# A change to a kernel

A Trainium2 kernel in raw Bass. Each change is traced through the code before it is run; then its result is given, and at the end why.

## The inputs

From the reference program:

~~~python
kernel_name = 'mk_adj_resnorm_d2_adj_r2_7e97f9'
_drawn_inputs = setup_inputs
def setup_inputs(seed: int=0):
    np.random.seed(seed)
    _w = jnp.asarray
    def _rec_inputs():
        import jax
        import jax.numpy as jnp
        _gk = jax.random.key(seed)
        x = -0.000929 + 1 * jax.random.normal(jax.random.fold_in(_gk, 1), (8192, 64), jnp.float32)
        _w = (1.0 + jnp.arange(8192, dtype=jnp.float32)) ** (-0.5)
        _w = _w / _w.mean()
        _pij = jnp.clip(0.000244141 * _w[:, None] * _w[None, :], 0.0, 1.0)
        _a = jax.random.uniform(jax.random.fold_in(_gk, 2), (8192, 8192)) < _pij
        _af = _a.astype(jnp.float32)
        adj = _af
        return (x, adj)
    x, adj = _rec_inputs()
    def _L0_gnn_setup():
        import jax, jax.numpy as jnp
        import numpy as np
        N, D_IN, D_OUT = (8192, 64, 64)
        AVG_DEG = 32.0
        L2_EPS = 1e-12
        key = jax.random.key(seed)
        kx, ka, kw, kb = jax.random.split(key, 4)
        X = jax.random.normal(kx, (N, D_IN), dtype=jnp.float32)
        adj = (jax.random.uniform(ka, (N, N)) < AVG_DEG / N).astype(jnp.float32)
        bound = 1.0 / np.sqrt(2 * D_IN)
        W = jax.random.uniform(kw, (2 * D_IN, D_OUT), dtype=jnp.float32, minval=-bound, maxval=bound)
        b = jax.random.uniform(kb, (D_OUT,), dtype=jnp.float32, minval=-bound, maxval=bound)
        return {'X': X, 'adj': adj, 'W': W, 'b': b}
    _L0_gnn_all = _L0_gnn_setup()
    _L0_gnn_in = {k: v for k, v in _L0_gnn_all.items() if k in ('W', 'b')}
    del _L0_gnn_all
    def _L1_gnn_setup():
        import jax, jax.numpy as jnp
        import numpy as np
        HOP = 2
        N = 8192
        HIDDEN = 64
        key = jax.random.key(seed)
        k1, k2, k3 = jax.random.split(key, 3)
        user_embs = jax.random.normal(k1, (N, HIDDEN), dtype=jnp.float32)
        adj = jax.random.uniform(k2, (N, N), dtype=jnp.float32)
        limit = float(np.sqrt(6.0 / (2 * HIDDEN + HIDDEN)))
        W = jax.random.uniform(k3, (HOP, 2 * HIDDEN, HIDDEN), dtype=jnp.float32, minval=-limit, maxval=limit)
        return {'user_embs': user_embs, 'adj': adj, 'W': W}
    _L1_gnn_all = _L1_gnn_setup()
    _L1_gnn_in = {k: v for k, v in _L1_gnn_all.items() if k in ('W',)}
    del _L1_gnn_all
    return {'x': x, 'adj': adj, 'L0_gnn_W': _L0_gnn_in['W'], 'L0_gnn_b': _L0_gnn_in['b'], 'L1_gnn_W': _L1_gnn_in['W']}
def setup_inputs(seed=0):
    import zlib
    import numpy as np
    out = dict(_drawn_inputs(seed))
    spreads = {}
    factors = {}
    for name, (base, spread) in spreads.items():
        noise = np.random.default_rng([zlib.crc32(name.encode()), seed]).standard_normal(out[name].shape)
        drawn = base * np.exp(spread * noise) if base else spread * noise
        out[name] = jnp.asarray(drawn.astype(out[name].dtype))
    for name, factor in factors.items():
        out[name] = (out[name] * factor).astype(out[name].dtype)
    return out
~~~

## The kernel

This version passes the check below. Parts that the changes do not touch are left out, as marked.

~~~python
from contextlib import ExitStack
import concourse.bass as bass
from concourse import mybir
ALU = mybir.AluOpType
ACT = mybir.ActivationFunctionType
AX = mybir.AxisListType
F32 = mybir.dt.float32
BF16 = mybir.dt.bfloat16
F8 = mybir.dt.float8e4
F32R = mybir.dt.float32r
U8 = mybir.dt.uint8
U32 = mybir.dt.uint32
P = 128
N = 8192
D = 64
BLK = 1024
NB = N // BLK
TB = BLK // P
HALF = BLK // 2
QH = TB // 2
NW = BLK // 16
STEPS = 2 * NB
ALL = STEPS * NB
XHI, XMID, XLO, YLO, YHI, YMID, PARTS = 0, 64, 128, 192, 256, 320, 384
GROUPS = 3
# ... lines 26 to 31 left out
LAST_ROWS = [7, 0, 6, 1, 5, 2, 4, 3]
ROWS = list(range(NB - 1, -1, -1)) + LAST_ROWS
def halves(row, col, one, two):
    return [(row, col, h, one, two) for h in range(2)]
def unit_order():
    units = []
    for row, col, one, two in [(6, 6, 1, 0), (5, 5, 1, 0), (7, 7, 1, 0), (6, 7, 1, 0), (5, 6, 1, 0), (5, 7, 1, 0),
                               (6, 7, 0, 1), (5, 7, 0, 1), (4, 4, 1, 0), (5, 6, 0, 1)]:
        units += halves(row, col, one, two)
    for row in range(4, -1, -1):
        if row < 4:
            units += halves(row, row, 1, 0)
        for col in range(NB - 1, row, -1):
            units += halves(row, col, 1, 1)
    for row in LAST_ROWS:
        for col in list(range(1, row + 1)) + [0]:
            units += halves(row, col, 0, 1)
# ... lines 49 to 54 stand in the diff
    sums = []
    if one:
        sums.append(("one", row))
    if two:
        sums.append(("two" if col > row else "low", row))
    return sums
OPENED, CLOSED = {}, {}
for _u, _unit in enumerate(UNITS):
# ... lines 63 to 71 left out
def acc_of(sum):
    kind, row = sum
    return ACC_ONE[row] if kind == "one" else ACC_TWO if kind == "two" else LAST_ROWS.index(row) % 3
def saved_before(sum, h):
    least = 0
    for (other, half), count in SAVED.items():
        if half == h and acc_of(other) == acc_of(sum) and CLOSED[other, half] < OPENED[sum, h]:
            least = max(least, count)
    return least
def last_of(k):
    kind = "one" if k < NB else "low"
    return CLOSED[(kind, ROWS[k]), 1]
OWN_AFTER = [6, 9, 15] + [min(last_of(k) + 2, NU - 1) for k in range(3, 2 * NB)]
UPPER_AFTER = [None, 16, 21] + [last_of(k) + 2 for k in range(3, NB)]
TURN_AFTER = [3, 7, 11, 17] + [last_of(k) + 3 for k in range(3, 2 * NB - 1)]
# ... lines 87 to 95 left out
LN_EPS = 1e-5
L2_EPS = 1e-12
def gnn_kernel(nc, x, adj, w0, b0, w1, out):
# ... lines 99 to 101 left out
    with ExitStack() as ctx:
        def sb(name, shape, dt):
            return ctx.enter_context(nc.sbuf_tensor(name, shape, dt))
        def psum(name, shape, dt):
            return ctx.enter_context(nc.psum_tensor(name, shape, dt))
        def sem(name):
            return ctx.enter_context(nc.semaphore(name))
        packed_at = -(-nc.sbuf_base // 32) * 32
        packed = sb("packed", [P, NB * NB * 2 * TB * NW], U8)
        def place():
            return -(-nc.sbuf_base // 32) * 32
        def over(name, at, shape):
            return nc.alloc_sbuf_tensor_at(name, shape, F32R, offset=at)
        wide_at = place()
        raw = sb("raw", [P, 4, 2 * BLK], F32)
        marks = sb("marks", [P, 2, QH, BLK], F8)
        planes = sb("planes", [P, 2, TB, HALF], F8)
        wide = over("wide", wide_at, [P, AHEAD, TB, HALF])
        feats, feats_at = [], []
        for g in range(GROUPS):
            feats_at.append(place())
            feats.append(sb(f"feats{g}", [P, N // P, P], BF16))
        row_bytes = TB * P * 4
        y_high = sb("y_high", [P, 4, TB, P], F32R)
# ... lines 126 to 130 left out
        def pair_of(high, mid, low, J):
            return high[:, J - 4] if J >= 4 else mid[:, J - 2] if J >= 2 else low[:, J]
        def y_pair(J):
            return pair_of(y_high, y_mid, y_low, J)
        def x2_pair(J):
            return pair_of(x2_high, x2_mid, x2_low, J)
        zpart = sb("zpart", [P, NB, TB * D], F32)
        agg = [sb(f"agg{g}", [P, BLK], F32) for g in range(GROUPS)]
        featT = sb("featT", [P, HALF], F32)
        src = sb("src", [P, TB * D], F32)
        z = sb("z", [P, TB * D], F32)
        twos = sb("twos", [P, 2, TB * 4, NW], U8)
        kept_y = twos[:, 0].rearrange("p a n -> p (a n)").bitcast(F32)
        sq = agg[0][:, 0:TB * D]
        rest = agg[1][:, 0:TB * D]
        nonzero = sb("nonzero", [P, NB * TB, NB], F32)
        result = nc.alloc_sbuf_tensor_at("result", [P, 2, TB * D], F32, offset=packed_at + 2 * TB * NW)
# ... lines 148 to 158 stand in the diff
        w_y_self = w_own[:, 4 * D:6 * D].rearrange("p (n c) -> p n c", n=2)
        w_x2_self = w_own[:, 6 * D:8 * D].rearrange("p (n c) -> p n c", n=2)
        w_a0 = sb("w_a0", [P, D], F32)
# ... lines 162 to 167 stand in the diff
        root = sb("root", [P, TB], F32)
        minus_half = sb("minus_half", [P, TB], F32)
        ones = sb("ones", [P, 1], F32)
        worth = sb("worth", [P, QH], F32)
        wrong = sb("wrong", [1, 1], F32)
        wrong_int = sb("wrong_int", [1, 1], mybir.dt.int32)
        general = packed[:, :].bitcast(F32)
# ... lines 175 to 178 left out
        ps_epi = psum("ps_epi", [P, HALF], F32)
        banks = [ps_epi, ps_pack]
        consts = sem("consts")
# ... lines 182 to 198 left out
        x2_ready = sem("x2_ready")
        src_landed = sem("src_landed")
        src_read = sem("src_read")
        epi_filled = sem("epi_filled")
        epi_drained = sem("epi_drained")
        chain = sem("chain")
        half_chain = [sem(f"half_chain{n}") for n in range(2)]
# ... lines 206 to 212 stand in the diff
        unit_done = sem("unit_done")
        sums_saved = sem("sums_saved")
        turned = sem("turned")
        turn_saved = sem("turn_saved")
# ... lines 217 to 219 left out
        upper_read = sem("upper_read")
        tanh_done = sem("tanh_done")
        masked_y = sem("masked_y")
        masked_x2 = sem("masked_x2")
        pair_step = sem("pair_step")
        y_pair_ready = sem("y_pair_ready")
        y7_step = sem("y7_step")
        y_summed = sem("y_summed")
        summed = sem("summed")
# ... lines 229 to 248 left out
        def tiles(ap):
            return ap.rearrange("p (t d) -> p t d", d=D)
        def spread(ap):
            return ap.unsqueeze(2).to_broadcast([P, TB, D])
        def part(J, col):
            return feats[col // P][:, bass.ds(J * TB, TB), col % P:col % P + D]
        def bytes_of(J, I, h):
            width = TB * NW
            return packed[:, bass.ds(((J * NB + I) * 2 + h) * width, width)]
        def words_of(J, I, h):
            width = TB * NW
            ap = packed[:, bass.ds(((J * NB + I) * 2 + h) * width, width)].bitcast(U32)
            return ap.rearrange("p (a n) -> p a n", a=TB)
# ... lines 262 to 268 stand in the diff
        CHUNKS = N // BLK
        g_base = [3, 3 + GC[0] * NT, 3 + (GC[0] + GC[1]) * NT]
        def unless_binary(eng):
            eng.wait_ge(checked, CHECK)
# ... lines 273 to 278 left out
        def _(sp):
# ... lines 280 to 286 left out
            def load_block(J, order, first=False):
                for k, I in enumerate(order):
                    load_step(J, I, J * NB + k, first and k == 0)
                    if k == 5:
                        if not first:
                            sp.wait_ge(src_read, J)
                        sp.dma_start(tiles(src[:, :]), x_t[J]).then_inc(src_landed, 16)
# ... lines 294 to 301 left out
            for m, J in enumerate(LAST_ROWS):
                sp.wait_ge(out_ready, m + 1)
                sp.dma_start(out_t[J], tiles(result[:, m % 2])).then_inc(out_stored[m % 2], 16)
# ... lines 305 to 324 left out
        def _(act):
            load_x(act, 0, NB - 2, xin_landed_2)
            act.wait_ge(zeroed, 2)
            for dst, src_ap in [
                (w_self[0:D, 0, 0:D], w0[0:D, :]), (w_self[0:D, 0, D:2 * D], w0[D:2 * D, :]),
                (w_self[D:P, 1, 0:D], w0[0:D, :]), (w_self[D:P, 1, D:2 * D], w0[D:2 * D, :]),
# ... lines 331 to 337 stand in the diff
            ]:
                act.dma_start(dst, src_ap).then_inc(weights_landed, 16)
            def count_block(J, order):
                for k, I in enumerate(order):
                    for u in range(4):
                        act.wait_ge(marked, J * 4 * NB + (4 * k + u + 1))
                        for q in range(2):
                            words = raw[:, u, q * BLK:(q + 1) * BLK]
                            ins = act.activation(words, words.bitcast(U32), ACT.Sign,
                                                 accum_out=nonzero[:, bass.ds(J * TB + (2 * u + q), 1), I])
                        ins.then_inc(counted, 1)
# ... lines 349 to 355 left out
            def low_bits(u):
                act.wait_ge(twos_ready, u + 1)
                if u >= AHEAD:
                    act.wait_ge(unit_done, u - AHEAD + 1)
                elif u == AHEAD - 1:
                    act.wait_ge(product_done, ALL)
# ... lines 362 to 368 stand in the diff
                    act.wait_ge(own_weighed, 2 * k)
                act.activation(featT[:, :], ps_epi[:, :], ACT.Copy).then_inc(turn_saved, 1)
            def save_sum(key):
                (kind, row), h = key
                act.wait_ge(unit_done, CLOSED[key] + 1)
                k = NB - 1 - row if kind != "low" else NB + LAST_ROWS.index(row)
                if kind == "one":
                    target = agg[1]
                    if k > 0:
                        act.wait_ge(own_weighed, 2 * k)
                elif kind == "two":
                    target = agg[0]
                    if k > 1:
                        act.wait_ge(upper_weighed, k - 1)
                else:
                    target = agg[k % 2]
# ... lines 385 to 388 left out
                act.activation(target[:, h * HALF:(h + 1) * HALF], acc[acc_of((kind, row))][:, h, :], ACT.Copy,
# ... lines 390 to 394 left out
            for u in range(NU + AHEAD + 8):
                if u < NU:
                    low_bits(u)
                for k in range(2 * NB):
                    if TURN_AFTER[k] + 3 == u:
# ... lines 400 to 411 left out
        def _(pool):
# ... lines 413 to 415 left out
            for q in range(QH):
                for half in range(2):
                    pool.wait_ge(bits_ready, 1 + 2 * q + half)
                    pool.affine_select(out=pow2[:, q, :], in_=pow2[:, q, :], compare_op=ALU.not_equal,
                                       fill=float(2 ** (2 * q + half)) / 2, base=-half * NW,
                                       pattern=[[-1, NW]], channel_multiplier=1).then_inc(bits_ready, 1)
            def split_feats(J, ap, col, lo, count, base, done, rest=rest, tiles_of=slice(0, TB)):
                whole, left = tiles(ap)[:, tiles_of], tiles(rest)[:, tiles_of]
                hi, mid, low = (part(J, c)[:, tiles_of] for c in (col, col + D, lo))
                pool.tensor_copy(hi, whole).then_inc(split, 1)
                pool.wait_ge(split, count * 4 + (base + 1))
                pass_wait(pool)
                pool.tensor_tensor(left, whole, hi, ALU.subtract).then_inc(split, 1)
# ... lines 429 to 432 left out
                pool.tensor_tensor(low, left, mid, ALU.subtract).then_inc(split, 1)
                pool.wait_ge(split, count * 4 + (base + 4))
                pool.sem_inc(done, 1)
# ... lines 436 to 438 left out
            for k, I in enumerate(ORDER_FIRST):
                pool.wait_ge(xin_landed if I >= NB - 2 else xin_landed_2, 16)
                split_feats(I, zpart[:, I, :], XHI, XLO, k, 0, x_ready)
            pool.memset(feats[YHI // P][:, :, :], 0.0).then_inc(consts, 1)
            pool.memset(minus_half[:, :], -0.5).then_inc(consts, 1)
            pool.memset(ident[:, :], 0.0).then_inc(consts, 1)
            pool.wait_ge(consts, 3)
            pool.affine_select(out=ident[:, :], in_=ident[:, :], compare_op=ALU.not_equal, fill=1.0,
                               base=0, pattern=[[-1, P]], channel_multiplier=1).then_inc(consts, 1)
            def epilogue_one(J):
                power(J * 2 + 1)
                power(J * 2 + 2)
# ... lines 451 to 458 stand in the diff
                epilogue_one(J)
                pool.wait_ge(masked_y, J - 3)
                pass_wait(pool)
                split_pair(y_high[:, bass.ds(J - 4, 1)].rearrange("p o t c -> p (o t) c"), kept_y, z[:, :],
                           y_pair_ready)
            for n in range(4):
# ... lines 465 to 521 stand in the diff
                    pool.wait_ge(steps, value)
                    pool.tensor_tensor(root[:, 0:1], stat[:, 0:1], minus_half[:, 0:1], ALU.pow).then_inc(rooted, 1)
                with pool.Fori(0, NT) as J:
                    general_power(J * GC[0] + (g_base[0] + 12))
                    general_power(J * GC[0] + (g_base[0] + 20))
# ... lines 527 to 529 left out
        def _(pe):
            def pack(J, s):
# ... lines 532 to 537 left out
                for a in range(TB):
                    for q in range(QH):
                        mm = pe.matmul(ps_pack[:, a * NW:(a + 1) * NW], marks[:, h, q, a * P:(a + 1) * P],
                                       pow2[:, q, :], start=q == 0, stop=q == QH - 1)
                mm.then_inc(pack_done, 1)
            def multiply(I, h, groups, start, opens=()):
                pass_wait(pe)
                for a in range(TB):
                    for g in groups:
                        mm = pe.matmul(acc[g][:, h, :], feats[g][:, I * TB + a, :], planes[:, h, a, :],
                                       start=(start or g in opens) and a == 0, stop=a == TB - 1,
                                       skip_group_check=True)
                return mm
            def turn(half, bank):
                pe.wait_ge(consts, CONSTS)
                pass_wait(pe)
                for t in range(2):
                    pair = 2 * half + t
                    mm = pe.transpose(bank[:, t * P:(t + 1) * P], src[:, pair * P:(pair + 1) * P],
                                      ident[:, :])
                mm.then_inc(epi_filled, 1)
            def weigh(bank, first_tile, count, products, width):
                pe.wait_ge(weights_landed, WEIGHTS)
                pass_wait(pe)
                for t in range(count):
                    tile = first_tile + t
                    rows = slice(tile * P, (tile + 1) * P)
                    turned = featT[:, tile // 2 * P:(tile // 2 + 1) * P]
                    for n, (lhs, w, col) in enumerate(products):
                        at = t * width + col
                        sums, weights = (turned, w[:, tile % 2]) if lhs is None else (lhs[:, rows], w)
                        mm = pe.matmul(bank[:, at:at + weights.shape[1]], sums, weights, start=n == 0,
                                       stop=n == len(products) - 1, skip_group_check=True)
                mm.then_inc(epi_filled, 1)
            ONE = [(None, w_self, 0), (agg[2], w_y[:, :], 2 * D), (agg[0], w_a0[:, :], D), (agg[1], w_a1[:, :], D)]
            def epilogue_one(J, piece):
# ... lines 574 to 579 left out
                if piece < 2:
                    turn(piece, ps_epi)
                else:
                    weigh(ps_epi, 2 * (piece - 2), 2, ONE, 3 * D)
            def block_one(J, order, rows, first=False, last=False):
                slow = order in (ORDER_FIRST, ORDER_LOW)
                opening = order.index(0)
                for s in range(STEPS):
                    k, h = divmod(s, 2)
                    I = order[k]
# ... lines 590 to 600 left out
                    if first and k == opening:
                        pe.wait_ge(consts, CONSTS)
# ... lines 603 to 634 left out
            for pair in range(4):
                pe.wait_ge(acc_saved, 2 * NB - 1 + pair // 2)
                if pair >= 2:
                    pe.wait_ge(epi_drained, USES_1 * NB - 6 + pair + 1)
                weigh(banks[pair % 2], 2 * pair, 2, ONE, 3 * D)
            def check_sums():
# ... lines 641 to 644 left out
                pe.matmul(ps_pack[0:1, 0:ALL], ones[:, :], packsum[:, :], start=True, stop=False)
                counts = nonzero[:, :, :].rearrange("p (j h q) i -> p q j i h", j=NB, h=2)
                for q in range(QH):
                    mm = pe.matmul(ps_pack[0:1, 0:ALL], worth[:, q:q + 1], counts[:, q], start=False,
# ... lines 649 to 670 stand in the diff
                else:
                    pe.wait_ge(own_read, k)
                for half in range(2):
                    pe.wait_ge(sums_saved, SAVED[(kind, ROWS[k]), half])
                    for t in range(4):
                        tile = 4 * half + t
                        at = ps_pack[:, tile * D:(tile + 1) * D]
                        pe.matmul(at, featT[:, tile // 2 * P:(tile // 2 + 1) * P], w_of[:, tile % 2], start=True,
                                  stop=False, skip_group_check=True)
                        mm = pe.matmul(at, sums[:, tile * P:(tile + 1) * P], w[:, :], start=False, stop=True,
                                       skip_group_check=True)
                    mm.then_inc(own_weighed, 1)
            def weigh_upper(k):
                turns = sum(1 for at in TURN_AFTER if at < UPPER_AFTER[k])
                pe.wait_ge(turn_saved, turns)
                if k > 1:
                    pe.wait_ge(upper_read, k - 1)
# ... lines 688 to 694 stand in the diff
                row, col, h, one, two = UNITS[u]
                pe.wait_ge(high_ready, u + 1)
                pe.wait_ge(low_ready, u + 1)
                for key in sums_of(UNITS[u]):
                    if key[0] == "one":
                        if col == 7:
                            pe.wait_ge(y7_step, 4)
                        else:
                            pe.wait_ge(y_pair_ready, 3 if col >= 4 else 7 - col)
                    else:
                        pe.wait_ge(x2_ready, NB - col)
# ... lines 706 to 712 left out
                    pair = y_pair(col) if key[0] == "one" else x2_pair(col)
                    for a in range(TB):
                        mm = pe.matmul(acc[acc_of(key)][:, h, :], pair[:, a, :], wide[:, u % AHEAD, a, :],
                                       start=begins and a == 0, stop=a == TB - 1, skip_group_check=True)
                mm.then_inc(unit_done, 1)
            for u in range(NU):
# ... lines 719 to 721 left out
                for k in range(2 * NB):
                    if OWN_AFTER[k] == u:
                        weigh_own(k)
                    if k < NB and UPPER_AFTER[k] == u:
                        weigh_upper(k)
                    if TURN_AFTER[k] == u:
                        turn_own(k)
            with pe.If(unless_binary(pe) > 0):
# ... lines 730 to 732 left out
                for L in range(3):
                    with pe.Fori(0, NT) as J:
                        m = J + L * NT
                        for c in range(CHUNKS):
# ... lines 737 to 742 left out
                            for a in range(TB):
                                mm = pe.transpose(acc[0][:, a // 4, (a % 4) * P:(a % 4 + 1) * P],
                                                  raw[:, c % 2, a * P:(a + 1) * P], ident[:, :])
                            mm.then_inc(turned_chunk, 1)
                            pe.wait_ge(saved_chunk, m * CHUNKS + (c + 2))
                            pass_wait(pe)
                            for a in range(TB):
                                mm = pe.matmul(ps_epi[:, 0:D + 1], agg[0][:, a * P:(a + 1) * P],
                                               features[L][:, c * TB + a, :], start=c + a == 0,
                                               stop=c == CHUNKS - 1 and a == TB - 1)
                            mm.then_inc(added_chunk, 1)
                        at = J * GC[L] + g_base[L]
                        pe.wait_ge(steps, at + 2)
                        pass_wait(pe)
                        pe.transpose(ps_pack[0:D, 0:P], z[:, 0:D], ident[:, :])
                        pe.transpose(ps_pack[0:D, P:2 * P], src[:, 0:D], ident[:, :]).then_inc(small_done, 1)
                        pe.wait_ge(steps, at + 3)
                        pass_wait(pe)
                        if L == 0:
                            pe.matmul(acc[1][:, 0, 0:2 * D], featT[0:D, P:2 * P], w_self[0:D, 0, :], start=True, stop=True)
                            pe.matmul(acc[1][:, 0, D:2 * D], featT[0:D, 0:P], w_a0[0:D, :], start=False, stop=True,
                                      skip_group_check=True).then_inc(small_done, 1)
                        else:
                            w, w_of = (w_y, w_y_self) if L == 1 else (w_x2, w_x2_self)
                            pe.matmul(acc[1][:, 0, 0:D], featT[0:D, P:2 * P], w_of[0:D, 0, :], start=True, stop=False)
# ... lines 768 to 770 left out
        def _(dve):
            def mark(J, s, pair, first=False):
                k, h = divmod(s, 2)
                u = 2 * h + pair
# ... lines 775 to 777 left out
                out_ap = marks[:, h, 2 * pair:2 * pair + 2, :].rearrange("p q c -> p (q c)")
                dve.tensor_scalar(out_ap.bitcast(U8), raw[:, u, :], 1.0, 64.0, ALU.is_equal,
                                  ALU.mult).then_inc(marked, 1)
            def save_pack(J, s, I):
                dve.wait_ge(pack_done, J * STEPS + (s + 1))
                dve.tensor_scalar(bytes_of(J, I, s % 2), ps_pack[:, :], 1.0, None, ALU.mult, ALU.add,
                                  accum_out=packsum[:, bass.ds((J * NB + I) * 2 + s % 2, 1)]).then_inc(pack_saved, 1)
            def expand(J, I, h, used, wide=None):
                if used is not None:
                    dve.wait_ge(product_done, used)
                    pass_wait(dve)
                words = words_of(J, I, h)
                wide = planes[:, h, :, :].bitcast(U32) if wide is None else wide
                for bit in range(8):
                    shift, op = (6 - bit, ALU.logical_shift_left) if bit < 7 else (1, ALU.logical_shift_right)
                    ins = dve.tensor_scalar(wide[:, :, bit * NW // 4:(bit + 1) * NW // 4], words, shift,
                                            0x40404040, op, ALU.bitwise_and)
                ins.then_inc(planes_ready, 1)
            def save_acc(h, groups):
                for g in groups:
                    ins = dve.tensor_scalar(agg[g][:, h * HALF:(h + 1) * HALF], acc[g][:, h, :], 0.5, None, ALU.mult)
                if 2 in groups:
                    ins.then_inc(acc_saved, 1)
            class Chain:
# ... lines 802 to 806 left out
                def step(self, ins):
                    ins.then_inc(chain, 1)
# ... lines 809 to 821 left out
            def weighed_one(J, pair, bank=ps_epi):
                c = Chain(J * C1, 3 + pair)
                dve.wait_ge(epi_filled, J * USES_1 + (3 + pair))
# ... lines 825 to 831 left out
                dve.tensor_tensor(tiles(z[:, cols]), tiles(z[:, cols]), ps[:, :, 0:D],
                                  ALU.add).then_inc(epi_drained, 1)
            def finish_one(J, n, half=None):
# ... lines 835 to 839 left out
                def step(ins):
                    ins.then_inc(chain if half is None else half_chain[half], 1)
                if n == 0:
                    dve.wait_ge(epi_drained, J * USES_1 + (USES_1 if half != 0 else USES_1 - 2))
                elif n in (4, 12):
                    power = 1 if n == 4 else 2
                    if half is not None:
                        power = 2 * power - 1 + half
                    dve.wait_ge(root_ready, J * 2 + power)
                elif half is None:
# ... lines 850 to 852 left out
                if n == 0:
                    step(dve.tensor_tensor(zt, zt, bias[:, :].unsqueeze(1).to_broadcast([P, count, D]), ALU.add))
                elif n == 1:
                    step(dve.scalar_tensor_tensor(sqt, zt, 0.0, zt, ALU.max, ALU.mult))
                elif n == 2:
                    step(dve.tensor_reduce(stat[:, t], sqt, AX.X, ALU.add))
                elif n == 3:
                    dve.tensor_scalar(stat[:, t], stat[:, t], L2_EPS ** 2, None, ALU.max).then_inc(stat_ready, 1)
                elif n == 4:
                    step(dve.scalar_tensor_tensor(zt, zt, 0.0, spread_half(root[:, :]), ALU.max, ALU.mult))
                elif n == 5:
                    step(dve.tensor_tensor(zt, zt, xt, ALU.add))
                elif n == 6:
                    if half is None:
                        dve.sem_inc(src_read, 1)
                    step(dve.tensor_reduce(mean[:, t], zt, AX.X, ALU.add))
                elif n == 7:
                    step(dve.tensor_scalar(mean[:, t], mean[:, t], -1.0 / D, None, ALU.mult))
                elif n == 8:
                    step(dve.tensor_tensor(zt, zt, spread_half(mean[:, :]), ALU.add))
                elif n == 9:
                    step(dve.tensor_tensor(sqt, zt, zt, ALU.mult))
                elif n == 10:
                    step(dve.tensor_reduce(stat[:, t], sqt, AX.X, ALU.add))
                elif n == 11:
                    dve.tensor_scalar(stat[:, t], stat[:, t], 1.0 / D, LN_EPS, ALU.mult,
                                      ALU.add).then_inc(stat_ready, 1)
                elif n == 12:
                    ins = dve.tensor_tensor(zt, zt, spread_half(root[:, :]), ALU.mult)
                    ins.then_inc(y_ready if half != 1 else half_chain[1], 1)
            def keep_y(J):
# ... lines 884 to 886 left out
                dve.tensor_scalar(kept_y.bitcast(U32), z[:, :].bitcast(U32), HIGH_PARTS, None,
                                  ALU.bitwise_and).then_inc(masked_y, 1)
            def block_one(J, order, first=False, last=False, keep=False):
                for s in range(STEPS):
# ... lines 891 to 894 left out
                    late = 3 * (s - shift - 5) + 1
                    def mark_next(pair):
                        if not (last and s + 2 >= STEPS):
                            mark(J, s + 2, pair)
# ... lines 899 to 903 left out
                    if s == STEPS - 1:
                        dve.wait_ge(x_ready, NB) if first else dve.wait_ge(x1_ready, J)
                        if keep:
                            dve.wait_ge(y_pair_ready, J - 4)
# ... lines 908 to 918 left out
                    if not first and 0 <= late < 13:
                        finish_one(J - 1, late)
                    if keep and late == 13:
# ... lines 922 to 929 left out
                    if not first:
                        for n in (late + 1, late + 2):
                            if 0 <= n < 13:
                                finish_one(J - 1, n)
            dve.memset(feats[YLO // P][:, :, YLO % P:YLO % P + D], 0.0).then_inc(lo_zeroed, 1)
            for s in range(2):
                for pair in range(2):
                    mark(0, s, pair, first=True)
            save_pack(0, 0, 7)
            dve.wait_ge(pack_saved, 1)
            expand(0, 7, 0, None)
# ... lines 941 to 946 stand in the diff
            with dve.Fori(2, 4) as J:
                block_one(J, ORDER_LOW)
            block_one(4, ORDER_HIGH)
            with dve.Fori(5, NB - 1) as J:
                block_one(J, ORDER_HIGH, keep=True)
# ... lines 952 to 957 stand in the diff
                elif u == 0:
                    dve.wait_ge(y_pair_ready, 3)
                words = words_of(row, col, h)
                room = twos[:, u % 2].rearrange("p (a g) n -> p a (g n)", a=TB).bitcast(U32)
                for g in range(4):
# ... lines 963 to 968 stand in the diff
                    dve.wait_ge(unit_done, u - AHEAD + 1)
                elif u == AHEAD - 1:
                    dve.wait_ge(product_done, ALL)
# ... lines 972 to 978 stand in the diff
                high_bits(u)
            save_turned(NB - 1, 0)
            save_turned(NB - 1, 1, ps_pack)
            degrees(NB - 1)
# ... lines 983 to 988 left out
            for pair in range(2):
                weighed_one(NB - 1, pair, banks[pair])
# ... lines 991 to 1001 left out
            dve.wait_ge(y_ready, NB)
            dve.tensor_scalar(rest[:, 0:HALF // 2].bitcast(U32), z[:, 0:HALF // 2].bitcast(U32), HIGH_PARTS, None,
                              ALU.bitwise_and).then_inc(y7_step, 1)
            dve.wait_ge(half_chain[1], 11)
# ... lines 1006 to 1013 stand in the diff
                                  apply_absolute_value=True).then_inc(checked, 1)
                dve.wait_ge(checked, 4)
                dve.tensor_copy(wrong_int[:, :], wrong[:, :]).then_inc(checked, 1)
                dve.wait_ge(checked, 5)
                dve.sem_inc(checked, 1)
            def add_own(k):
                J = ROWS[k]
                into = z[:, :] if k < NB else result[:, k % 2]
                if 0 < k < NB:
                    dve.wait_ge(x2_ready, k)
                if k >= NB + 2:
                    dve.wait_ge(out_stored[k % 2], 16 * ((k - NB) // 2))
                if k >= NB:
                    dve.wait_ge(unit_done, OPENED[("low", LAST_ROWS[0]), 0])
                dve.wait_ge(own_weighed, 2 * k + 2)
                if k == NB:
                    dve.tensor_copy(into, ps_pack[:, :]).then_inc(own_read, 1)
                else:
                    if k > NB:
                        dve.wait_ge(upper_read, NB - 1 - J)
                    dve.tensor_tensor(into, ps_pack[:, :], zpart[:, J, :], ALU.add).then_inc(own_read, 1)
            def keep_upper(k):
                dve.wait_ge(upper_weighed, k)
                dve.wait_ge(own_read, k + 1)
                dve.tensor_copy(zpart[:, ROWS[k], :], ps_epi[:, :]).then_inc(upper_read, 1)
            def keep_x2(k):
                dve.wait_ge(tanh_done, k + 1)
                if k > 0:
# ... lines 1042 to 1051 stand in the diff
                    dve.wait_ge(normed, count + n)
                if n == 0:
                    dve.wait_ge(x1_sum_ready, k - NB + 1)
                    dve.wait_ge(tanh_done, k + 1)
                    ins = dve.tensor_tensor(r, r, x1_sum, ALU.add)
                elif n == 1:
                    dve.sem_inc(x1_used, 1)
                    ins = dve.tensor_reduce(mean[:, :], tiles(r), AX.X, ALU.add)
                elif n == 2:
                    ins = dve.tensor_scalar(mean[:, :], mean[:, :], -1.0 / D, None, ALU.mult)
                elif n == 3:
                    ins = dve.tensor_tensor(tiles(r), tiles(r), spread(mean[:, :]), ALU.add)
                elif n == 4:
                    ins = dve.tensor_tensor(sq_out, r, r, ALU.mult)
                elif n == 5:
                    ins = dve.tensor_reduce(stat[:, :], tiles(sq_out), AX.X, ALU.add)
                elif n == 6:
                    ins = dve.tensor_scalar(stat[:, :], stat[:, :], 1.0 / D, LN_EPS, ALU.mult, ALU.add)
                else:
                    dve.wait_ge(normed, count + 7)
                    dve.wait_ge(root_ready, k + 11)
                    dve.tensor_tensor(tiles(r), tiles(r), spread(root[:, :]), ALU.mult).then_inc(out_ready, 1)
                if n < 7:
                    ins.then_inc(normed, 1)
# ... lines 1076 to 1078 left out
            for u in range(5, NU + 16):
# ... lines 1080 to 1094 left out
                for k in range(2 * NB):
# ... lines 1096 to 1099 left out
                    if 0 < k < NB and max(ADD_AFTER[k], UPPER_AFTER[k] + 3) + 1 == u:
# ... lines 1101 to 1112 left out
            with dve.If(unless_binary(dve) > 0):
# ... lines 1114 to 1119 left out
                class General:
                    def __init__(self, base):
                        self.base, self.count = base, 0
                    def step(self, ins):
                        ins.then_inc(steps, 1)
# ... lines 1125 to 1127 left out
                zt, own, square = z[:, 0:D], src[:, 0:D], agg[2][:, 0:D]
                def general_norm(g, powers):
                    g.step(dve.tensor_reduce(mean[:, 0:1], zt, AX.X, ALU.add))
                    g.step(dve.tensor_scalar(mean[:, 0:1], mean[:, 0:1], -1.0 / D, None, ALU.mult))
                    g.step(dve.tensor_scalar(zt, zt, mean[:, 0:1], None, ALU.add))
                    g.step(dve.tensor_tensor(square, zt, zt, ALU.mult))
                    g.step(dve.tensor_reduce(stat[:, 0:1], square, AX.X, ALU.add))
                    g.step(dve.tensor_scalar(stat[:, 0:1], stat[:, 0:1], 1.0 / D, LN_EPS, ALU.mult, ALU.add))
                    dve.wait_ge(rooted, powers)
                    pass_wait(dve)
                    g.step(dve.tensor_scalar(zt, zt, root[:, 0:1], None, ALU.mult))
                for L in range(3):
                    with dve.Fori(0, NT) as J:
                        m = J + L * NT
                        for c in range(CHUNKS):
# ... lines 1143 to 1145 left out
                            dve.tensor_copy(agg[0][:, :], acc[0][:, :, :].rearrange("p b n -> p (b n)")
# ... lines 1147 to 1188 left out
def kernel(x, adj, L0_gnn_W, L0_gnn_b, L1_gnn_W):
# ... lines 1190 to 1195 left out
    ins = [nc.dram_tensor(name, a.shape, mybir.dt.from_np(a.dtype), kind="ExternalInput").ap()
# ... lines 1197 to 1200 left out
~~~

## The check

Each version is built for the chip and then run in the instruction-level simulator with its race detector on. The run must end, and the outputs must be finite and agree with the reference within bounds. A version can fail by a data race, a semaphore race, a deadlock, NaN or inf, wrong values, a read of memory that it has not written, or a refusal by the build. The simulator fills memory that was never written with NaN and refuses most reads of bytes that still belong to an earlier tile. The race detector takes semaphore waits and drains, with what follows from them, as order. Queue order serves between TensorE's matmuls and transposes, except in the row-tile case below; on another engine it does not order a compute instruction's write after an earlier compute instruction's read, whatever the distance. It also counts as data races, when nothing orders them, two engines on one PSUM bank and 32-partition quadrant, reads included; two matmuls from different row tiles of one tiling mode into one bank and quadrant; and two Pool instructions in which different Q7 cores both read or both write the same 16 partitions, the cores being counted from each operand's start partition. A wait on an engine's compute instruction covers its earlier compute instructions. Most reads of SBUF or PSUM bytes last written under another tensor's name are refused, padding included.

## Change 1, to the kernel above

~~~diff
--- before.py
+++ after.py
@@ -49,6 +49,7 @@
     return units
 UNITS = unit_order()
 NU = len(UNITS)
+THIRD = min(u for u, unit in enumerate(UNITS) if unit[4] and unit[1] <= unit[0])
 AHEAD = 3
 def sums_of(unit):
     row, col, h, one, two = unit
@@ -148,11 +149,22 @@
         y_sum = agg[2][:, 0:TB * D]
         y_kept = agg[2][:, TB * D:2 * TB * D]
         x2_kept = nonzero[:, :, :].rearrange("p t i -> p (t i)")
-        x1_sum = agg[2][:, 0:TB * D]
-        sq_out = agg[2][:, TB * D:2 * TB * D]
+        x1_sum = src[:, :]
+        sq_out = x2_kept
+        def twos_of(u):
+            if u < THIRD:
+                return twos[:, u % 2]
+            late = agg[2][:, :].bitcast(U8) if (u - THIRD) // 2 % 2 == 0 else twos[:, :, :, :].rearrange(
+                "p h a n -> p (h a n)")
+            return late.rearrange("p (h a n) -> p h a n", h=2, n=NW)[:, u % 2]
+        def twos_pair(u):
+            late = agg[2][:, :].bitcast(U32) if (u - THIRD) // 2 % 2 == 0 else twos[:, :, :, :].rearrange(
+                "p h a n -> p (h a n)").bitcast(U32)
+            return late.rearrange("p (a c) -> p a c", a=2 * TB)
         packsum = sb("packsum", [P, ALL], F32)
         pow2 = sb("pow2", [P, QH, NW], BF16)
         ident = sb("ident", [P, P], F32)
+        ident_r = sb("ident_r", [P, P], F32R)
         bias = sb("bias", [P, D], F32)
         w_own = sb("w_own", [P, 8 * D], F32)
         w_self = w_own[:, 0:4 * D].rearrange("p (n c) -> p n c", n=2)
@@ -162,6 +174,8 @@
         w_a1 = sb("w_a1", [P, 2 * D], F32)
         w_y = sb("w_y", [P, D], F32)
         w_x2 = sb("w_x2", [P, D], F32)
+        w_y_pair = sb("w_y_pair", [P, D], F32)
+        w_x2_pair = sb("w_x2_pair", [P, D], F32)
         rdeg = sb("rdeg", [P, TB], F32)
         mean = sb("mean", [P, TB], F32)
         stat = sb("stat", [P, TB], F32)
@@ -206,7 +220,8 @@
         stat_ready = sem("stat_ready")
         root_ready = sem("root_ready")
         y_ready = sem("y_ready")
-        own_ready = sem("own_ready")
+        ident_ready = sem("ident_ready")
+        y_step = sem("y_step")
         twos_ready = sem("twos_ready")
         high_ready = sem("high_ready")
         low_ready = sem("low_ready")
@@ -262,7 +277,7 @@
         C1 = 17
         BITS = 1 + 2 * QH
         CONSTS = 4
-        WEIGHTS = 16 * 17
+        WEIGHTS = 16 * 18
         GC = [22, 5, 12]
         CHECK = 6
         NT = N // P
@@ -331,7 +346,9 @@
                 (w_a0[0:D, :], w0[D:2 * D, :]), (w_a0[D:P, :], w0[D:2 * D, :]),
                 (w_a1[0:D, 0:D], w0[D:2 * D, :]), (w_a1[D:P, D:2 * D], w1[0, 0:D, :]),
                 (w_y[0:D, :], w1[0, 0:D, :]), (w_y[D:P, :], w1[0, 0:D, :]),
-                (w_x2[0:D, :], w1[1, 0:D, :]), (w_x2[D:P, :], w1[1, 0:D, :]),
+                (w_x2[0:D, :], w1[1, 0:D, :]),
+                (w_y_pair[:, :], w1[0, 0:D, :].unsqueeze(1).to_broadcast([D, 2, D])),
+                (w_x2_pair[:, :], w1[1, 0:D, :].unsqueeze(1).to_broadcast([D, 2, D])),
                 (w_y_self[0:D, 0, :], w1[0, D:2 * D, :]), (w_y_self[D:P, 1, :], w1[0, D:2 * D, :]),
                 (w_x2_self[0:D, 0, :], w1[1, D:2 * D, :]), (w_x2_self[D:P, 1, :], w1[1, D:2 * D, :]),
                 (bias[:, :], b0.rearrange("(a d) -> a d", a=1).to_broadcast([P, D])),
@@ -362,7 +379,7 @@
                 else:
                     act.wait_ge(counted, 2 * ALL)
                 out_ap = wide[:, u % AHEAD].rearrange("p a (g b n) -> p (a g) b n", b=2, n=NW)[:, :, 0, :]
-                act.activation(out_ap, twos[:, u % 2].bitcast(F8), ACT.Abs).then_inc(low_ready, 1)
+                act.activation(out_ap, twos_of(u).bitcast(F8), ACT.Abs).then_inc(low_ready, 1)
             def save_turned(k):
                 act.wait_ge(turned, k + 1)
                 if k > 0:
@@ -451,8 +468,8 @@
                 pool.wait_ge(y_ready, J + 1)
                 split_feats(J, z[:, :], YHI, YLO, J, 4 * NB, x1_ready)
             def split_pair(pair, kept, whole, done):
-                pool.tensor_copy(pair[:, :, 0:D], tiles(kept)).then_inc(pair_step, 1)
-                pool.tensor_tensor(pair[:, :, D:2 * D], tiles(whole), tiles(kept), ALU.subtract).then_inc(done, 1)
+                pool.tensor_copy(pair[:, :, 0:2 * D:2], tiles(kept)).then_inc(pair_step, 1)
+                pool.tensor_tensor(pair[:, :, 1:2 * D:2], tiles(whole), tiles(kept), ALU.subtract).then_inc(done, 1)
             with pool.Fori(0, 4) as J:
                 epilogue_one(J)
             with pool.Fori(4, NB - 1) as J:
@@ -465,57 +482,15 @@
                 power(2 * NB - 1 + n, slice(TB // 2 * (n % 2), TB // 2 * (n % 2 + 1)))
             pool.wait_ge(product_done, ALL)
             def add_pair(into, pair, done):
-                pool.tensor_tensor(tiles(into), pair[:, :, 0:D], pair[:, :, D:2 * D], ALU.add).then_inc(done, 1)
-            def own(k):
-                if k > 1:
-                    pool.wait_ge(turned, k)
-                J = ROWS[k]
-                if k < NB:
-                    pool.wait_ge(y_pair_ready, 3 if J >= 4 else 7 - J)
-                    add_pair(src[:, :], y_pair(J), own_ready)
-                else:
-                    pool.wait_ge(x2_ready, NB - J)
-                    add_pair(src[:, :], x2_pair(J), own_ready)
-            def convert_y(J):
-                n = 3 - J
-                if n > 0:
-                    pool.wait_ge(y_pair_ready, n + 3)
-                pool.tensor_tensor(tiles(y_sum), part(J, YHI), part(J, YMID), ALU.add).then_inc(summed, 1)
-                pool.wait_ge(summed, n + 1)
-                pool.tensor_tensor(tiles(y_sum), tiles(y_sum), part(J, YLO), ALU.add).then_inc(y_summed, 1)
-                pool.wait_ge(masked_y, n + 4)
-                split_pair(y_pair(J), y_kept, y_sum, y_pair_ready)
-            def split_x2(k):
-                pool.wait_ge(masked_x2, k + 1)
-                split_pair(x2_pair(7 - k), x2_kept, z[:, :], x2_ready)
+                pool.tensor_tensor(tiles(into), pair[:, :, 0:2 * D:2], pair[:, :, 1:2 * D:2], ALU.add).then_inc(done, 1)
             def sum_x1(k):
                 if k > NB:
                     pool.wait_ge(x1_used, k - NB)
                 add_pair(x1_sum, y_pair(ROWS[k]), x1_sum_ready)
-            own(1)
-            convert_y(3)
-            split_x2(0)
-            own(2)
-            split_x2(1)
-            convert_y(2)
-            own(3)
-            split_x2(2)
-            convert_y(1)
-            own(4)
-            split_x2(3)
-            convert_y(0)
-            for k in range(5, NB):
-                own(k)
-                split_x2(k - 1)
-            own(NB)
-            split_x2(NB - 1)
             pool.wait_ge(y_pair_ready, 7)
+            pool.wait_ge(turned, 1)
             for k in range(NB, 2 * NB):
                 sum_x1(k)
-                if k == NB:
-                    own(k + 1)
-                if k + 2 < 2 * NB:
-                    own(k + 2)
                 power(k + 11)
             with pool.If(unless_binary(pool) > 0):
                 def general_power(value):
@@ -649,22 +624,32 @@
                                    stop=q == QH - 1)
                 mm.then_inc(sums_ready, 1)
             def turn_own(k):
+                read = sum(1 for at in UPPER_AFTER if at is not None and at <= TURN_AFTER[k])
+                if read:
+                    pe.wait_ge(upper_read, read)
                 if k == 0:
                     pe.wait_ge(epi_drained, USES_1 * NB)
                     pe.wait_ge(half_chain[1], 11)
                     pe.wait_ge(y_ready, NB)
+                    for pair in range(4):
+                        mm = pe.transpose(ps_epi[:, pair * P:(pair + 1) * P], z[:, pair * P:(pair + 1) * P], ident[:, :])
                 else:
-                    pe.wait_ge(own_ready, k)
+                    J = ROWS[k]
+                    pe.wait_ge(ident_ready, 1)
                     pe.wait_ge(turn_saved, k)
-                read = sum(1 for at in UPPER_AFTER if at is not None and at <= TURN_AFTER[k])
-                if read:
-                    pe.wait_ge(upper_read, read)
-                whole = z if k == 0 else src
-                for pair in range(4):
-                    mm = pe.transpose(ps_epi[:, pair * P:(pair + 1) * P], whole[:, pair * P:(pair + 1) * P], ident[:, :])
+                    if k < NB:
+                        pe.wait_ge(y_pair_ready, 3 if J >= 4 else 7 - J)
+                    else:
+                        pe.wait_ge(x2_ready, NB - J)
+                    own = y_pair(J) if k < NB else x2_pair(J)
+                    for pair in range(4):
+                        for n in range(2):
+                            mm = pe.matmul(ps_epi[:, pair * P:(pair + 1) * P],
+                                           own[:, 2 * pair:2 * pair + 2, :].rearrange("p t c -> p (t c)")[:, n:4 * D:2], ident_r[:, :],
+                                           start=n == 0, stop=n == 1, skip_group_check=True)
                 mm.then_inc(turned, 1)
             def weigh_own(k):
-                kind, w_of, w, sums = ("one", w_y_self, w_y, agg[1]) if k < NB else ("low", w_x2_self, w_x2, agg[k % 2])
+                kind, w_of, w, sums = ("one", w_y_self, w_y_pair, agg[1]) if k < NB else ("low", w_x2_self, w_x2_pair, agg[k % 2])
                 pe.wait_ge(turn_saved, k + 1)
                 if k == 0:
                     pe.wait_ge(checked, 4)
@@ -688,7 +673,7 @@
                 for half in range(2):
                     pe.wait_ge(sums_saved, SAVED[("two", ROWS[k]), half])
                 for tile in range(TB):
-                    mm = pe.matmul(ps_epi[:, tile * D:(tile + 1) * D], agg[0][:, tile * P:(tile + 1) * P], w_x2[:, :],
+                    mm = pe.matmul(ps_epi[:, tile * D:(tile + 1) * D], agg[0][:, tile * P:(tile + 1) * P], w_x2_pair[:, :],
                                    start=True, stop=True, skip_group_check=True)
                 mm.then_inc(upper_weighed, 1)
             def multiply_unit(u):
@@ -941,6 +926,8 @@
             block_one(0, ORDER_FIRST, first=True)
             dve.memset(ones[:, :], 1.0).then_inc(checked, 1)
             dve.tensor_reduce(worth[:, :], pow2[:, :, :], AX.X, ALU.add).then_inc(checked, 1)
+            dve.wait_ge(consts, CONSTS)
+            dve.tensor_copy(ident_r[:, :], ident[:, :]).then_inc(ident_ready, 1)
             dve.wait_ge(checked, 2)
             dve.tensor_scalar(worth[:, :], worth[:, :], -2.0, None, ALU.mult).then_inc(checked, 1)
             block_one(1, ORDER_FIRST)
@@ -952,6 +939,10 @@
             block_one(NB - 1, ORDER_LAST, last=True, keep=True)
             def two_bits(u):
                 row, col, h = UNITS[u][:3]
+                if u >= THIRD:
+                    if h == 0:
+                        two_bits_pair(u)
+                    return
                 if u >= 2:
                     dve.wait_ge(low_ready, u - 1)
                     dve.wait_ge(high_ready, u - 1)
@@ -963,6 +954,19 @@
                     ins = dve.tensor_scalar(room[:, :, g * NW // 4:(g + 1) * NW // 4], words, 6 - 2 * g, 0xC0C0C0C0,
                                             ALU.logical_shift_left, ALU.bitwise_and)
                 ins.then_inc(twos_ready, 1)
+            def two_bits_pair(u):
+                row, col = UNITS[u][:2]
+                if u > THIRD:
+                    dve.wait_ge(low_ready, u - 2)
+                    dve.wait_ge(high_ready, u - 2)
+                width = TB * NW
+                words = packed[:, (row * NB + col) * 2 * width:(row * NB + col + 1) * 2 * width].bitcast(U32).rearrange(
+                    "p (a n) -> p a n", a=2 * TB)
+                room = twos_pair(u)
+                for g in range(4):
+                    ins = dve.tensor_scalar(room[:, :, g * NW // 4:(g + 1) * NW // 4], words, 6 - 2 * g, 0xC0C0C0C0,
+                                            ALU.logical_shift_left, ALU.bitwise_and)
+                ins.then_inc(twos_ready, 2)
             def high_bits(u):
                 dve.wait_ge(twos_ready, u + 1)
                 if u >= AHEAD:
@@ -972,7 +976,7 @@
                 else:
                     dve.wait_ge(counted, 2 * ALL)
                 out_ap = wide[:, u % AHEAD].rearrange("p a (g b n) -> p (a g) b n", b=2, n=NW)[:, :, 1, :]
-                dve.tensor_scalar(out_ap, twos[:, u % 2], 128.0, 2.0, ALU.is_ge, ALU.mult).then_inc(high_ready, 1)
+                dve.tensor_scalar(out_ap, twos_of(u), 128.0, 2.0, ALU.is_ge, ALU.mult).then_inc(high_ready, 1)
             def expand_unit(u):
                 if u + 1 < NU:
                     two_bits(u + 1)
@@ -1006,8 +1010,8 @@
             dve.tensor_scalar(rest[:, HALF // 2:HALF].bitcast(U32), z[:, HALF // 2:HALF].bitcast(U32), HIGH_PARTS, None,
                               ALU.bitwise_and).then_inc(y7_step, 1)
             dve.wait_ge(y7_step, 2)
-            dve.tensor_copy(y_pair(7)[:, :, 0:D], tiles(rest)).then_inc(y7_step, 1)
-            dve.tensor_tensor(y_pair(7)[:, :, D:2 * D], tiles(z[:, :]), tiles(rest), ALU.subtract).then_inc(y7_step, 1)
+            dve.tensor_copy(y_pair(7)[:, :, 0:2 * D:2], tiles(rest)).then_inc(y7_step, 1)
+            dve.tensor_tensor(y_pair(7)[:, :, 1:2 * D:2], tiles(z[:, :]), tiles(rest), ALU.subtract).then_inc(y7_step, 1)
             def check_wrong():
                 dve.wait_ge(sums_ready, 1)
                 dve.tensor_reduce(wrong[:, :], ps_pack[0:1, 0:ALL], AX.X, ALU.max,
@@ -1042,10 +1046,22 @@
                     dve.wait_ge(x2_ready, k)
                 dve.tensor_scalar(x2_kept.bitcast(U32), z[:, :].bitcast(U32), HIGH_PARTS, None,
                                   ALU.bitwise_and).then_inc(masked_x2, 1)
+                dve.wait_ge(masked_x2, k + 1)
+                pair = x2_pair(ROWS[k])
+                dve.tensor_copy(pair[:, :, 0:2 * D:2], tiles(x2_kept)).then_inc(pair_step, 1)
+                dve.tensor_tensor(pair[:, :, 1:2 * D:2], tiles(z[:, :]), tiles(x2_kept), ALU.subtract).then_inc(x2_ready, 1)
             def keep_sum(J):
-                dve.wait_ge(y_summed, 4 - J)
+                n = 3 - J
+                dve.tensor_tensor(tiles(y_sum), part(J, YHI), part(J, YMID), ALU.add).then_inc(y_step, 1)
+                dve.wait_ge(y_step, 3 * n + 1)
+                dve.tensor_tensor(tiles(y_sum), tiles(y_sum), part(J, YLO), ALU.add).then_inc(y_step, 1)
+                dve.wait_ge(y_step, 3 * n + 2)
                 dve.tensor_scalar(y_kept.bitcast(U32), y_sum.bitcast(U32), HIGH_PARTS, None,
-                                  ALU.bitwise_and).then_inc(masked_y, 1)
+                                  ALU.bitwise_and).then_inc(y_step, 1)
+                dve.wait_ge(y_step, 3 * n + 3)
+                dve.tensor_copy(y_pair(J)[:, :, 0:2 * D:2], tiles(y_kept)).then_inc(pair_step, 1)
+                dve.tensor_tensor(y_pair(J)[:, :, 1:2 * D:2], tiles(y_sum), tiles(y_kept),
+                                  ALU.subtract).then_inc(y_pair_ready, 1)
             def finish_row(k, n):
                 r, count = result[:, k % 2], (k - NB) * 7
                 if 0 < n < 7:
~~~

### Trace

1. Hunks in the diff's order.
- `THIRD`: index of the first unit with `two` and column at or below its row.
- `x1_sum` moves to `src` and `sq_out` to `x2_kept` (bytes of `nonzero`). `twos_of` and `twos_pair` alternate `agg[2]` and `twos`.
- `ident_r`, `w_y_pair` and `w_x2_pair` are new tensors.
- `own_ready` goes; `ident_ready` and `y_step` come. `WEIGHTS` becomes 16*18.
- ACT weight DMAs: the lower `w_x2` half goes and two broadcast loads come. ACT `low_bits` reads `twos_of(u)`.
- Pool: interleaved `split_pair` and `add_pair`; `own`, `convert_y` and `split_x2` go.
- PE: `turn_own` uses matmuls with `ident_r`; `weigh_own` and `weigh_upper` use the pair weights.
- DVE: the `ident_r` copy, `two_bits_pair`, `high_bits` through `twos_of`, an interleaved y7 pair, and `keep_x2`/`keep_sum` now make the pairs.

2. Indexing of the late buffers. All units come through `halves`, so `THIRD` is even and h = u % 2. `agg[2]` holds 1024*4 = 4096 bytes, as `twos` does (2*32*64). In `twos_pair` there are 16 rows of 64 words; row h*8+a, group g starts at byte h*2048 + a*256 + g*64. `twos_of` gives h*2048 + (4a+g)*64, the same byte. The source is 2*512 bytes at `(row * NB + col) * 2 * width`, both halves adjacent, as `words_of` has them. The layouts agree.

3. Reuse of those buffers.
- With T = `THIRD`: `two_bits_pair(T)` writes `agg[2]`, T+2 writes `twos`, T+4 writes `agg[2]`.
- T+2: `wait_ge(low_ready, u - 2)` is low_ready >= T, and likewise high_ready, so units through T-1 have been read out of `twos`.
- T+4: the wait is for T+2, so units T and T+1 are done with `agg[2]`. A middle trip u = T+20 has the same distance, and so does the last pair.
- Liveness: the call for u comes after `high_bits(u - 2)`, so the high count is already met. ACT's low unit u-3 needs `unit_done` of u-5, which precedes it. No cycle forms.

4. `twos_ready` now rises by 2 at each pair. At T it goes from T to T+2. `high_bits(T)` and `low_bits(T)` want T+1, and T+1 wants T+2. Only DVE increments it. The Trainium skill states that compute semaphores step by 1; it reports no failure for a 2, and both values stand for the same completed instruction. A small risk of refusal remains.

5. First use of `agg[2]` at T has no wait of its own. Who used it before?
- PE read it in the last `weigh` with `ONE`; DVE waits on `epi_filled` in `weighed_one`.
- `keep_sum` uses `y_sum` and `y_kept`. `keep_sum(0)` increments `y_pair_ready` to 7, which unit (0,0) needs on PE.
- Before T, row 0 still has fourteen units after (0,0). DVE `high_bits` of those waits on `unit_done, u - AHEAD + 1`, so it waits for unit (0,0), and through it for DVE's last read of `agg[2]`. Closed.

6. `keep_sum` on DVE. Three `y_step` increments per call: n=0 waits 1, 2, 3; n=1 waits 4, 5, 6; n=3 waits 10, 11, 12. Each read after write is fenced.
- The removed `pool.wait_ge(y_pair_ready, n + 3)` guarded the rewriting of `y_sum` against the previous call's reads. No replacement wait opens the new call.
- `high_bits(u)` has `dve.wait_ge(twos_ready, u + 1)`, a wait on a DVE instruction issued, for units below `THIRD`, between `high_bits(u - 2)` and `high_bits(u - 1)`. Two expansions after a `keep_sum`, that wait covers everything before it, including the subtraction. Rows 3, 2, 1 and 0 bring 10, 12, 14 and 16 units. The exact call sites are left out; calls paced by rows are covered.

7. `y_pair_ready` now has two incrementing engines: Pool for 1 to 3, DVE for 4 to 7. DVE executes `dve.wait_ge(y_pair_ready, 3)` at u == 0, so its increments follow Pool's and no wait can be met by a mixed set. That wait also covers Pool's writes of `part(J, ...)`. `pair_step` has no printed wait.

8. `keep_x2(k)`: the mask, a wait for `masked_x2` k+1, the copy, then the subtraction to `x2_ready`. The next call waits `x2_ready, k` before masking, and `add_own` waits `x2_ready, k` before rewriting `z`. Both close. The placement of `x2_high`, `x2_mid`, `y_mid` and `y_low` over older buffers, and the call order of `keep_x2` against `keep_sum`, are left out. `product_done, ALL` is waited for on DVE at u = 2, which covers PE's reads of `feats`.

9. `src` as `x1_sum`. Old readers are PE `turn` and DVE `finish_one`. Pool waits `turned, 1`; that turn waited for `y_ready, NB` and `half_chain[1]` at 11. The eleven increments of half 1 include n = 12, after the n = 5 read of `xt`. The later rewrite waits on `x1_used`. Pool's read of `y_pair(7)` is behind `y_pair_ready, 7`, whose DVE instruction follows the y7 writes.

10. `sq_out` on `x2_kept`: the first write is in row k = 8 after `tanh_done` 9, which needs row 7's low sum. Its column 0 unit waits `x2_ready` 8, the last reader of `x2_kept`. Later rows are fenced by `normed`.

11. `turn_own`, k >= 1. `own[:, 2*pair:2*pair+2, :]` flattens to 256 columns; `[n:4*D:2]` takes 128, ordered tile then feature. The product with the identity gives the same transpose as the removed `src` path. n = 0 starts, n = 1 adds; each pair closes before the next start clears the bank's bits, and data of earlier columns stays. Stationary and moving operands are both F32R, and `ident_r` is written as F32R by `tensor_copy` after `consts` 4.
- Waits: k = 4, J = 3 wants `y_pair_ready` 4, which unit (3,3) already needed. k = 9, J = 0 wants `x2_ready` 8, which row 7's column 0 already needed. No new deadlock.

12. Weights. Interleaving makes partitions 2d and 2d+1 of an accumulator the two parts of feature d, so weight row d must stand twice. The `unsqueeze(1).to_broadcast([D, 2, D])` source gives w[0], w[0], w[1], w[1], and so on. The count is one removed and two added, so 17 becomes 18. The destination is [128, 64] against a [64, 2, 64] source, both 8192 elements; the Trainium skill lets the two patterns have different slowest dims when it picks k. Whether the builder insists on equal shapes is not visible. `ONE` still has `w_y` in the old layout, matching the un-interleaved `feats`. The general path's printed products slice weights at `0:D`.

13. Space per partition. Large printed tensors: 65536+32768+8192+8192+49152+16384+16384+12288+2048*3+4096+2048 = 221184. Small ones before the change: about 5120 plus some 300. The growth is 512+256+256 = 1024, giving about 227630 against 229376 (224 KiB). Hidden allocations and the builder's starting base prevent an exact total; it is tight but not shown to exceed.

14. Forecast: no certain fault. The riskiest new access is `two_bits_pair(THIRD)` into `agg[2]`, closed by the `unit_done` waits behind `y_pair_ready` 7. Residual risks are the broadcast DMA's shape, the space total and overlays hidden from view. The version is expected to pass.

Verdict before the run: it passes the check (chance of passing: 70 in 100).

### Result

The version passed the check. It also gave the right result on a Trainium2 chip.

## Why change 1 passed

A near version deadlocked:

~~~text
DeadlockException: Deadlock detected!
simulate(): machine quiescent with 21 timeline(s) still parked — deadlock:
  core 0 I-11043: parked on SemWait { wait: SyncWait { sync_type: semaphore, id: 135, ant_name: Some("high_ready"), wait_mode: sem_ge_imm, wait_value: Some(78), wait_reg: None }, receive_overhead_ns: 12 }
  core 0 I-16731: parked on SemWait { wait: SyncWait { sync_type: semaphore, id: 135, ant_name: Some("high_ready"), wait_mode: sem_ge_imm, wait_value: Some(78), wait_reg: None }, receive_overhead_ns: 7 }
[cut]
~~~

From that version to this one:

~~~diff
--- before.py
+++ after.py
@@ -957,6 +957,7 @@
             def two_bits_pair(u):
                 row, col = UNITS[u][:2]
-                dve.wait_ge(low_ready, u - 2 if u > THIRD else u)
-                dve.wait_ge(high_ready, u - 2 if u > THIRD else u)
+                if u > THIRD:
+                    dve.wait_ge(low_ready, u - 2)
+                    dve.wait_ge(high_ready, u - 2)
                 width = TB * NW
                 words = packed[:, (row * NB + col) * 2 * width:(row * NB + col + 1) * 2 * width].bitcast(U32).rearrange(
~~~

The easiest place to break is the switch to pairs of units at `THIRD`. Counting `unit_order` gives 20 units from the opening list and 6+10+12+14+16 = 58 from rows 4 to 0, so `THIRD` is 78.

DVE calls `two_bits(78)` before `high_bits(77)`. At that moment DVE has issued `high_bits` only through unit 76, so `high_ready` can reach 77. The near version waited there for `u`, that is 78, an increment standing behind the wait on the same engine. The message shows two instructions, I-11043 and I-16731, parked on `high_ready` at 78. It names no engine; likely they are this DVE wait and PE's `pe.wait_ge(high_ready, u + 1)` for unit 77.

`if u > THIRD:` removes the impossible wait. It is not needed, because unit 78 writes `agg[2]`, not `twos`. Earlier users of `agg[2]` are closed by `y_pair_ready` 7, unit (0,0) and the `unit_done` waits in `high_bits`. For unit 80 the wait is for 78 while `high_bits(78)` is already issued, giving 79.

The deciding rule comes from the code: an engine's wait must not need an increment that its own stream issues later.

The trace in hindsight. Step 3 decided it: the call for u comes "after `high_bits(u - 2)`", so u-2 is met, while u, which the near version asked for at `THIRD`, is not. Step 5 gave the reason why the first pair needs no wait. The result settles the doubts of step 4 (increment of 2), step 12 (the broadcast load's shape) and step 13 (space; its 224 KiB limit leaves out the SWDGE scratch of the SBUF page, and the build accepted the kernel). Steps 6 and 8 rested on left-out call sites and overlays, and step 13 on hidden allocations.

To carry over. When a buffer is filled for two units at once ahead of its consumer, count which increments the same engine has already issued at the first call, and check that each wait asks for no more than that.
